# A change to a kernel

A Trainium2 kernel in raw Bass. Each change is traced through the code before it is run; then its result is given, and at the end why.

## The inputs

From the reference program:

~~~python
kernel_name = 'mk_prb_d2_jaxref_r8_67abf5'
~~~

The reference program's inputs, by name, type and shape:

~~~text
L0_attn_x_q: float32 [16, 256, 128]
L0_attn_w_q: float32 [16, 64, 128]
L0_attn_w_k: float32 [16, 64, 128]
L0_attn_w_v: float32 [16, 64, 128]
L0_attn_w_o: float32 [1024, 128]
L0_ffn_router_w: float32 [8, 128]
L0_ffn_w_gate: float32 [8, 128, 512]
L0_ffn_w_up: float32 [8, 128, 512]
L0_ffn_w_down: float32 [8, 512, 128]
L1_attn_Wq: float32 [128, 128]
L1_attn_Wk: float32 [128, 128]
L1_attn_Wv: float32 [256, 128]
L1_attn_Wg: float32 [256, 128]
L1_attn_Wo: float32 [128, 256]
L1_attn_gnorm_w: float32 [64]
L1_ffn_Wqkv: float32 [6, 128, 3072]
L1_ffn_q_scale: float32 [6, 64]
L1_ffn_k_scale: float32 [6, 64]
L1_ffn_Wo: float32 [6, 1024, 128]
L1_ffn_ln_g: float32 [6, 128]
L1_ffn_ln_b: float32 [6, 128]
L1_ffn_W1: float32 [6, 128, 682]
L1_ffn_b1: float32 [6, 682]
L1_ffn_W2: float32 [6, 341, 128]
L1_ffn_b2: float32 [6, 128]
~~~

## The kernel

This version passes the check below. Parts that the changes do not touch are left out, as marked.

~~~python
from contextlib import ExitStack
import numpy as np
import concourse.bass as bass
from concourse import mybir
F32 = mybir.dt.float32
BF16 = mybir.dt.bfloat16
ACT = mybir.ActivationFunctionType
ALU = mybir.AluOpType
AX = mybir.AxisListType
P = 128
SEQS, TOKENS, D = 16, 256, 128
BLOCKS = SEQS * TOKENS // P
BPS = TOKENS // P
# ... lines 14 to 16 left out
CONSTS = {}
# ... lines 18 to 54 left out
        bank = m.banks()
# ... lines 56 to 117 left out
def slice_of(name):
    at, n = CONSTS[name]
    return slice(at, at + n)
A_HEADS, A_DIM = 16, 64
A_CHUNKS = A_HEADS // 2
A_WIDE = A_HEADS * A_DIM
def causal_attention(nc, wq_dram, wk_dram, wv_dram, wo_dram, x1, xn_t, ident_f, ident_b, causal_b,
                     for_later):
    with ExitStack() as stack:
# ... lines 127 to 132 left out
        k_t = m.sb("k_t", [P, A_CHUNKS, TOKENS])
# ... lines 134 to 140 left out
        bank = m.banks()
        proj_bank, score_bank, turn_bank, out_bank = bank[0:2], bank[2:4], bank[4:6], bank[6:8]
        w_in, zeros_done = m.sem("w_in"), m.sem("zeros_done")
        xs_ready = m.sem("xs_ready")
# ... lines 145 to 161 left out
        def _(pool):
# ... lines 163 to 166 left out
            nc.gpsimd.tensor_copy(xs[:, :], xn_t[:, 0:TOKENS]).then_inc(xs_ready, 1)
            with pool.Fori(1, SEQS) as s:
                pool.wait_ge(v_psum, s * 4)
                nc.gpsimd.tensor_copy(xs[:, :], xn_t[:, bass.ds(s * TOKENS, TOKENS)]).then_inc(xs_ready, 1)
        @block.tensor
        def _(pe):
# ... lines 173 to 190 left out
            def job(s, ahead):
                for t in range(H + 3):
                    if t < H:
# ... lines 194 to 198 left out
                        nc.tensor.matmul(sc[:, 0:3 * P], ident_b[:, :], causal_b[:, :], start=True, stop=False)
                        nc.tensor.matmul(sc[:, 0:P], q[:, c, 0:P], k_t[:, c, 0:P], start=False, stop=False)
                        nc.tensor.matmul(sc[:, P:3 * P], q[:, c, P:TOKENS], k_t[:, c, :],
                                         start=False, stop=True).then_inc(scores_ready, 1)
                    elif ahead:
                        for c in range(3 * (t - H), min(3 * (t - H) + 3, C)):
                            if t == H and c == 0:
                                pe.wait_ge(xs_ready, s + 2)
                            project_qk(s + 1, c)
                    h = t - 2
                    if 0 <= h < H:
                        pe.wait_ge(probs_ready, s * H + h + 1)
                        pe.wait_ge(turned_sb, s * H + h)
                        for i, at in enumerate((0, P, 2 * P)):
                            last = nc.tensor.transpose(turn_bank[h % 2][:, i * P:(i + 1) * P],
                                                       probs[:, h % 4, at:at + P], ident_f)
# ... lines 215 to 241 left out
            pe.wait_ge(xs_ready, 1)
# ... lines 243 to 250 left out
        def copy_qk(copy, c, done):
# ... lines 252 to 254 left out
            copy(k_t[:, c, :], src[:, TOKENS:2 * TOKENS], 1.0).then_inc(done, 1)
# ... lines 256 to 346 left out
def mixture_of_experts(nc, router_dram, x1, xn_t, const, wg, wu, wd):
# ... lines 348 to 350 left out
    with ExitStack() as stack:
# ... lines 352 to 359 left out
        bank = m.banks()
        gate_bank, up_bank, down_bank, route_bank = bank[0:2], bank[2:4], bank[4:6], bank[6]
        rw_in, logits_psum, route, expo_done = m.sem("rw_in"), m.sem("logits_psum"), m.sem("route"), m.sem("expo_done")
        xs_ready, gate_psum, up_psum, gate_done = m.sem("xs_ready"), m.sem("gate_psum"), m.sem("up_psum"), m.sem("gate_done")
# ... lines 364 to 370 left out
        def _(pool):
            nc.gpsimd.tensor_copy(xs[:, :], xn_t[:, 0:TC * P]).then_inc(xs_ready, 1)
            with pool.Fori(1, CHUNKS) as n:
                pool.wait_ge(up_psum, n * E * FC)
                nc.gpsimd.tensor_copy(xs[:, :], xn_t[:, bass.ds(n * (TC * P), TC * P)]).then_inc(xs_ready, 1)
        @block.tensor
        def _(pe):
# ... lines 378 to 390 left out
            with pe.Fori(0, CHUNKS) as n:
                pe.wait_ge(xs_ready, n + 1)
# ... lines 393 to 477 left out
R_HEADS, R_DK, R_DV = 4, 32, 64
def retention_tables():
    half = R_DK // 2
# ... lines 481 to 497 left out
def retention(nc, wqkv_dram, wg_dram, wo_dram, gnorm_dram, x1, xn_t, const, eps):
    V_WIDE = R_HEADS * R_DV
    with ExitStack() as stack:
# ... lines 501 to 513 left out
        k_t = m.sb("k_t", [P, TOKENS])
# ... lines 515 to 523 left out
        bank = m.banks()
        w_in, zeroed = m.sem("w_in"), m.sem("zeroed")
        gate_psum, gate_done, xs_ready = m.sem("gate_psum"), m.sem("gate_done"), m.sem("xs_ready")
        qkv_psum, raw_ready, rot_steps, rot_ready = m.sem("qkv_psum"), m.sem("raw_ready"), m.sem("rot_steps"), m.sem("rot_ready")
# ... lines 528 to 542 left out
        def _(pool):
            nc.gpsimd.memset(q_t[:, :, :], 0.0).then_inc(zeroed, 1)
            cos = const[:, slice_of("ret_cos")].rearrange("p (b n) -> p b n", b=BPS)
            def job(s):
                pool.wait_ge(qkv_psum, s * BPS + 1)
                nc.gpsimd.tensor_copy(xs[:, :], xn_t[:, bass.ds(s * TOKENS, TOKENS)]).then_inc(xs_ready, 1)
                pool.wait_ge(raw_ready, BPS * (s + 1))
# ... lines 550 to 553 left out
        def _(pe):
# ... lines 555 to 565 left out
            with pe.Fori(0, SEQS) as s:
                pe.wait_ge(xs_ready, s + 1)
# ... lines 568 to 571 left out
                for half in range(2):
                    for b in range(BPS):
                        at = (half * BPS + b) * P
                        last = nc.tensor.transpose(bank[2][:, at:at + P], rot[:, b, half * P:(half + 1) * P], ident)
                last.then_inc(qk_turned, 1)
                pe.wait_ge(qk_sb, s + 1)
                for h in range(R_HEADS):
                    sc = bank[3 + h]
                    nc.tensor.matmul(sc[:, 0:TOKENS], k_t[:, 0:P], q_t[:, h, :], start=True, stop=True)
                    nc.tensor.matmul(sc[:, TOKENS:3 * P], k_t[:, P:TOKENS], q_t[:, h, P:TOKENS],
# ... lines 582 to 592 left out
                for b in range(BPS):
                    for c in range(2):
                        at = (b * 2 + c) * P
                        last = nc.tensor.transpose(bank[2][:, at:at + P],
# ... lines 597 to 605 left out
        def _(act):
# ... lines 607 to 610 left out
            with act.Fori(0, SEQS) as s:
                for b in range(BPS):
                    act.wait_ge(qkv_psum, s * BPS + b + 2)
                    nc.scalar.activation(raw[:, b, :], bank[b][:, 0:256], ACT.Copy)
                    nc.scalar.activation(v[:, b, :], bank[b][:, 256:512], ACT.Copy).then_inc(raw_ready, 1)
# ... lines 616 to 619 left out
                nc.scalar.activation(k_t[:, :], bank[2][:, TOKENS:2 * TOKENS], ACT.Copy).then_inc(qk_sb, 1)
# ... lines 621 to 630 left out
        def _(dve):
# ... lines 632 to 638 left out
            with dve.Fori(0, SEQS) as s:
                dve.wait_ge(raw_ready, BPS * (s + 1))
# ... lines 641 to 666 left out
LAYERS, HEADS, DIM, WINDOW = 6, 16, 64, 32
PAIRS = HEADS // 2
HIDDEN = 341
# ... lines 670 to 673 left out
def rotary_base():
    half = np.arange(0, DIM, 2, dtype=np.float32)
    inv_freq = (1.0 / np.float32(10000.0) ** (half / np.float32(DIM))).astype(np.float32)
    t = np.arange(TOKENS, dtype=np.float32)
    freqs = t[:, None] * inv_freq[None, :]
    base = ((half + np.float32(0.4 * DIM)) / np.float32(1.4 * DIM)).astype(np.float32)
    power = ((t - TOKENS // 2) / (WINDOW // 2)).astype(np.float32)
# ... lines 681 to 686 left out
def band_masks():
    i, j = np.arange(P)[:, None], np.arange(P)[None, :]
    own = np.where((j <= i) & (i - j <= WINDOW), 0.0, MASKED)
    before = np.where(i <= j[:, 0:WINDOW], 0.0, MASKED)
    return {"band": np.tile(own, (1, 4)), "band_prev": np.tile(before, (1, HEADS))}
def transformer(nc, t, y_t, const, ident_f, ident_b, eps):
    with ExitStack() as stack:
        m = Memory(nc, stack, "tr")
        wqkv = m.sb("wqkv", [P, 3 * HEADS * DIM])
# ... lines 696 to 703 left out
        band_b, prev_b = m.sb("band_b", [P, 4 * P], BF16), m.sb("prev_b", [P, 512], BF16)
# ... lines 705 to 710 left out
        q_even, q_odd, k_t = (m.sb(n, [P, PAIRS, TOKENS]) for n in ("q_even", "q_odd", "k_t"))
        v = m.sb("v", [P, BPS, HEADS * DIM])
        top, top_prev, neg_top = m.sb("top", [P, 8, 4]), m.sb("top_prev", [WINDOW, 4, 4]), m.sb("neg_top", [P, 8, 4])
        sums, sum_prev, inv = m.sb("sums", [P, 8, 4]), m.sb("sum_prev", [WINDOW, 4, 4]), m.sb("inv", [P, 8, 4])
        probs = m.sb("probs", [P, 4, 4, P])
        arg_prev = m.sb("arg_prev", [WINDOW, 4, 4, WINDOW])
        probs_prev = m.sb("probs_prev", [WINDOW, 4, 4, WINDOW])
        probs_t = m.sb("probs_t", [P, 2, 4 * P])
        probs_prev_t = m.sb("probs_prev_t", [P, 4, 4 * WINDOW])
        o_t = m.sb("o_t", [P, PAIRS, TOKENS])
        xf, centred, sq_f, ln_var, rstd_f, scaled, xn_f = (m.sb(n, [P, TOKENS]) for n in (
            "xf", "centred", "sq_f", "ln_var", "rstd_f", "scaled", "xn_f"))
        gelu = m.sb("gelu", [P, 3, TOKENS])
        hid = m.sb("hid", [P, 3, TOKENS])
        bank = m.banks()
        unit_bank, v_bank, score_bank, q_turn_bank, p_turn_bank, out_bank, misc_bank = (
            bank[0], bank[1], bank[2:4], bank[4], bank[5], bank[6], bank[7])
        w1_bank = (bank[1], bank[0], bank[1])
        S = {n: m.sem(n) for n in (
            "const_done", "zeroed", "wqkv_in", "wo_in", "ffn_in", "scales_in", "table_done",
            "xs_ready", "unit_psum", "raw_ready", "part1_done", "norm2_done", "ln_n_done", "inv_norm_done",
            "part2_done", "rot_done", "k_scaled", "unit_turned", "q_even_sb", "q_odd_sb", "k_sb",
            "v_psum", "v_sb", "prev_psum", "scores_psum", "top_done", "top_joined", "neg_top_done", "exp_done",
            "arg_scaled", "arg_ready", "exp_prev_done", "sum_prev_done", "sums_joined", "inv_done",
            "prev_normed", "prev_turned", "probs_ready", "turned", "turned_sb", "out_psum", "o_sb", "wo_psum", "y_added",
            "xf_ready", "mean_psum", "centred_done", "sq_f_done", "var_psum", "ln_var_done", "rstd_f_done",
            "scaled_done", "xn_f_done", "w1_psum", "gelu_done", "hid_done", "w2_psum", "ffn_added")}
        block = stack.enter_context(nc.Block())
        K = 8
        def jobs(eng, body, ffn_alone, layer_start):
            with eng.Fori(0, LAYERS) as layer:
                layer_start(layer)
                body(layer, 0, layer * SEQS, False, True)
                with eng.Fori(1, SEQS - 1) as s:
                    body(layer, s, layer * SEQS + s, True, True)
                body(layer, SEQS - 1, layer * SEQS + SEQS - 1, True, False)
                ffn_alone(layer * SEQS + SEQS - 1)
# ... lines 748 to 758 stand in the diff
        def _(sp):
            def load(layer):
                sp.wait_ge(S["v_psum"], layer * (4 * SEQS) + 3)
                sp.dma_start(wqkv[:, :], t["tr_qkv"][bass.ds(layer, 1), :, :].rearrange("o p n -> p (o n)")).then_inc(S["wqkv_in"], 16)
                sp.wait_ge(S["table_done"], layer + 1)
                sp.dma_start(qk_scales[:, :], t["tr_scales"][bass.ds(layer, 1), :].partition_broadcast(P).rearrange("p o n -> p (o n)")
                             ).then_inc(S["scales_in"], 16)
                sp.wait_ge(S["wo_psum"], layer * SEQS + 1)
                sp.dma_start(wo[:, :, :], t["tr_o"][bass.ds(layer, 1), :, :].rearrange("o (c p) f -> p (o c) f", p=P)).then_inc(S["wo_in"], 16)
                sp.wait_ge(S["ffn_added"], layer * SEQS + 1)
                sp.dma_start(w1[:, :], t["tr_w1"][bass.ds(layer, 1), :, :].rearrange("o p n -> p (o n)")).then_inc(S["ffn_in"], 16)
                for c, rows in enumerate(H_ROWS):
                    sp.dma_start(w2[0:rows, c, :], t["tr_w2"][bass.ds(layer, 1), c * P:c * P + rows, :].rearrange("o p n -> p (o n)")
                                 ).then_inc(S["ffn_in"], 16)
                sp.dma_start(vec[:, :], t["tr_vec"][bass.ds(layer, 1), :, :].rearrange("o p n -> p (o n)")).then_inc(S["ffn_in"], 16)
            with sp.Fori(0, LAYERS) as layer:
                load(layer)
        @block.gpsimd
        def _(pool):
            g = nc.gpsimd
            g.memset(ones[:, :], 1.0 / D).then_inc(S["zeroed"], 1)
            pool.wait_ge(S["zeroed"], 1)
            g.memset(xs[:, :, :], 0.0).then_inc(S["zeroed"], 1)
            pool.wait_ge(S["zeroed"], 2)
            g.memset(xf[:, :], 0.0).then_inc(S["zeroed"], 1)
            pool.wait_ge(S["zeroed"], 3)
            g.memset(q_even[:, :, :], 0.0).then_inc(S["zeroed"], 1)
            pool.wait_ge(S["zeroed"], 4)
            g.memset(q_odd[:, :, :], 0.0).then_inc(S["zeroed"], 1)
            pool.wait_ge(S["zeroed"], 5)
# ... lines 789 to 795 left out
            def products_written(pairs, extra=0):
                pool.wait_ge(S["part1_done"], 2 * pairs + extra)
                pool.wait_ge(S["k_scaled"], pairs)
            def load_xs(s, J, b):
                pool.wait_ge(S["v_psum"], 4 * J + 2 * b + 1)
                carry_wait()
                g.tensor_copy(xs[0:h, b, :], y_t[0:h, bass.ds(s * TOKENS + b * P, P)]).then_inc(S["xs_ready"], 1)
                if b == 0:
                    g.tensor_copy(xs[h:D, 0, 1:P], y_t[h:D, bass.ds(s * TOKENS, P - 1)]).then_inc(S["xs_ready"], 1)
                else:
                    g.tensor_copy(xs[h:D, 1, :], y_t[h:D, bass.ds(s * TOKENS + P - 1, P)]).then_inc(S["xs_ready"], 1)
                pool.wait_ge(S["xs_ready"], 4 * J + 2 * b + 2)
            def unit(U, b, u):
                kind = u % 2
                pool.wait_ge(S["raw_ready"], U + 1)
                pool.wait_ge(S["rot_done"], U + 1)
                src = raw[:, u % 2, :].rearrange("p (n d) -> p n d", d=DIM)
                cos = table[:, b, 2 * kind, :].unsqueeze(1).broadcast_to([P, 8, DIM])
                g.tensor_tensor(part1[:, u % 2, :].rearrange("p (n d) -> p n d", d=DIM), src, cos, ALU.mult).then_inc(S["part1_done"], 1)
            def scale_k(U, b, u):
                pool.wait_ge(S["rot_done"], U + 3)
                pool.wait_ge(S["inv_norm_done"], U + 1)
                r = rot[:, u, :].rearrange("p (n d) -> p n d", d=DIM)
                g.tensor_tensor(r, r, norm2[:, b, u, :].unsqueeze(2).broadcast_to([P, 8, DIM]), ALU.mult).then_inc(S["k_scaled"], 1)
            def load_xf(s, J):
                pool.wait_ge(S["centred_done"], J + 1)
                pool.wait_ge(S["y_added"], J + 1)
                carry_wait()
                g.tensor_copy(xf[0:h, :], y_t[0:h, bass.ds(s * TOKENS, TOKENS)]).then_inc(S["xf_ready"], 1)
                g.tensor_copy(xf[h:D, 1:TOKENS], y_t[h:D, bass.ds(s * TOKENS, TOKENS - 1)]).then_inc(S["xf_ready"], 1)
                pool.wait_ge(S["xf_ready"], 2 * J + 2)
# ... lines 827 to 842 stand in the diff
                J = layer * SEQS
                pool.wait_ge(S["ffn_added"], J + 1)
                load_xs(0, J, 0)
# ... lines 846 to 853 stand in the diff
                products_written(4 * F + 4)
                load_xf(SEQS - 1, F)
            jobs(pool, body, ffn_alone, layer_start)
        @block.tensor
        def _(pe):
            mm = nc.tensor.matmul
            def unit_project(U, b, u, first=False):
                if not first:
                    pe.wait_ge(S["raw_ready"], U)
                half = u // 2
                at = (u % 2) * HEADS * DIM + half * 512
                mm(unit_bank[:, :], xs[:, b, :], wqkv[:, at:at + 512], start=True, stop=True).then_inc(S["unit_psum"], 1)
            def unit_turn(U, b, u, J_unit):
                if u % 2:
                    pe.wait_ge(S["k_scaled"], 4 * J_unit + 2 * b + u // 2 + 1)
                else:
                    pe.wait_ge(S["rot_done"], U + 3)
                if u % 2:
                    pe.wait_ge(S["q_even_sb"], 4 * J_unit + 2 * b + u // 2 + 2)
                    pe.wait_ge(S["q_odd_sb"], 4 * J_unit + 2 * b + u // 2 + 2)
                else:
                    pe.wait_ge(S["k_sb"], 4 * J_unit + 2 * b + u // 2 + 1)
                for i in range(4):
                    last = nc.tensor.transpose(q_turn_bank[:, i * P:(i + 1) * P], rot[:, u, i * P:(i + 1) * P], ident_f)
                last.then_inc(S["unit_turned"], 1)
            def v_project(J, u):
                b, half = u // 2, u % 2
                if u:
                    pe.wait_ge(S["v_sb"], 4 * J + u)
                at = 2 * HEADS * DIM + half * 512
                mm(v_bank[:, :], xs[:, b, :], wqkv[:, at:at + 512], start=True, stop=True).then_inc(S["v_psum"], 1)
            def scores(J, k, has_ffn):
                b, g4 = k // 4, k % 4
                if k % 2 == 0:
                    n = 4 * J + 2 * b + g4 // 2 + 1 + 1
                    pe.wait_ge(S["q_even_sb"], n)
                    pe.wait_ge(S["q_odd_sb"], n)
                    pe.wait_ge(S["k_sb"], n)
                if k == 4:
                    if has_ffn:
                        pe.wait_ge(S["ln_var_done"], J)
                    else:
                        pe.wait_ge(S["ffn_added"], J + 1)
                if k in (4, 6):
                    scores_before(k // 2 - 2)
                pe.wait_ge(S["exp_done"], K * J + k - 1 + 2)
                sc = score_bank[k % 2]
                mm(sc[:, :], ident_b[:, :], band_b[:, :], start=True, stop=False)
                for i in range(4):
                    h = 4 * g4 + i
                    q = (q_even, q_odd)[h % 2]
                    tok = slice(b * P, (b + 1) * P)
                    last = mm(sc[:, i * P:(i + 1) * P], q[:, h // 2, tok], k_t[:, h // 2, tok], start=False, stop=i == 3)
                last.then_inc(S["scores_psum"], 1)
            def scores_before(half):
                at = half * 8 * WINDOW
                mm(misc_bank[0:WINDOW, at:at + 8 * WINDOW], ident_b[:, 0:WINDOW], prev_b[:, at:at + 8 * WINDOW], start=True, stop=False)
                for h in range(8 * half, 8 * half + 8):
                    q = (q_even, q_odd)[h % 2]
                    last = mm(misc_bank[0:WINDOW, h * WINDOW:(h + 1) * WINDOW], q[:, h // 2, P:P + WINDOW],
                              k_t[:, h // 2, P - WINDOW:P], start=False, stop=h == 8 * half + 7)
                last.then_inc(S["prev_psum"], 1)
            def turn_probs(J, k):
                pe.wait_ge(S["probs_ready"], K * J + k + 1)
                pe.wait_ge(S["turned_sb"], K * J + k + 1)
                for i in range(4):
                    last = nc.tensor.transpose(p_turn_bank[:, i * P:(i + 1) * P], probs[:, k % 4, i, :], ident_f)
                last.then_inc(S["turned"], 1)
            def outputs(J, k):
                b, g4 = k // 4, k % 4
                if k % 2 == 0:
                    pe.wait_ge(S["o_sb"], 4 * J + k // 2 + 1)
                    pe.wait_ge(S["v_sb"], 4 * J + 2 * b + (k % 4) // 2 + 1)
                pe.wait_ge(S["turned_sb"], K * J + k + 2)
                if b:
                    pe.wait_ge(S["prev_turned"], 4 * J + k - 4 + 1)
                for i in range(4):
                    h = 4 * g4 + i
                    rows = slice(h % 2 * DIM, (h % 2 + 1) * DIM)
                    at = (h // 2 % 4) * P
                    hd = slice(h * DIM, (h + 1) * DIM)
                    last = mm(out_bank[rows, at:at + P], v[:, b, hd], probs_t[:, k % 2, i * P:(i + 1) * P], start=True, stop=b == 0)
                    if b:
                        last = mm(out_bank[rows, at:at + WINDOW], v[P - WINDOW:P, 0, hd],
                                  probs_prev_t[P - WINDOW:P, g4, i * WINDOW:(i + 1) * WINDOW], start=False, stop=True)
                last.then_inc(S["out_psum"], 1)
            def project_out(J):
                pe.wait_ge(S["o_sb"], 4 * J + 4 + 1)
                pe.wait_ge(S["ffn_added"], J + 1)
                for c in range(PAIRS):
                    last = mm(misc_bank[:, 0:TOKENS], wo[:, c, :], o_t[:, c, :], start=c == 0, stop=c == PAIRS - 1)
                last.then_inc(S["wo_psum"], 1)
            def ffn_mean(F):
                pe.wait_ge(S["xf_ready"], 2 * F + 2)
                mm(misc_bank[:, 0:TOKENS], ones[:, :], xf[:, :], start=True, stop=True).then_inc(S["mean_psum"], 1)
            def ffn_var(F):
                pe.wait_ge(S["sq_f_done"], F + 1)
                mm(misc_bank[:, 0:TOKENS], ones[:, :], sq_f[:, :], start=True, stop=True).then_inc(S["var_psum"], 1)
            def ffn_w1(F, c):
                rows = H_ROWS[c]
                if c == 0:
                    pe.wait_ge(S["xn_f_done"], F + 1)
                if c == 2:
                    pe.wait_ge(S["hid_done"], 3 * F + 1)
                for i in range(2):
                    at = i * HIDDEN + c * P
                    last = mm(w1_bank[c][0:rows, i * TOKENS:(i + 1) * TOKENS], w1[:, at:at + rows], xn_f[:, :], start=True, stop=True)
                last.then_inc(S["w1_psum"], 1)
            def ffn_w2(F):
                pe.wait_ge(S["hid_done"], 3 * F + 3)
                for c, rows in enumerate(H_ROWS):
# ... lines 965 to 972 stand in the diff
                for k in range(K + 3):
                    if k < K:
                        scores(J, k, has_ffn)
                    if 2 <= k < K + 2:
                        turn_probs(J, k - 2)
                    if k == 3 and has_ffn:
                        ffn_var(J - 1)
                    if k < 4:
# ... lines 981 to 991 stand in the diff
                    if k >= 3:
                        outputs(J, k - 3)
                    if k == K + 1 and has_ffn:
                        ffn_w1(J - 1, 2)
                    if has_unit(k + 1, has_next):
                        next_unit(k + 1, J)
                    if k == K - 1 and has_ffn:
                        pe.wait_ge(S["v_sb"], 4 * J + 4)
                        ffn_w1(J - 1, 0)
                    if k == 1 and has_ffn:
                        ffn_mean(J - 1)
            def layer_start(layer):
# ... lines 1004 to 1011 stand in the diff
                plain_wait(pe)
                pe.wait_ge(S["wo_in"], 16 * (layer + 1))
                pe.wait_ge(S["ffn_in"], 16 * 5 * (layer + 1))
            def ffn_alone(F):
                project_out(F)
                ffn_mean(F)
                ffn_var(F)
                for c in range(3):
                    ffn_w1(F, c)
                ffn_w2(F)
                plain_wait(pe)
                pe.wait_ge(S["ffn_added"], F + 2)
            pe.sem_inc(S["v_psum"], 3)
            pe.sem_inc(S["wo_psum"], 1)
            pe.wait_ge(S["const_done"], 2)
            pe.wait_ge(S["zeroed"], 7)
            jobs(pe, body, ffn_alone, layer_start)
        @block.scalar
        def _(act):
            a = nc.scalar.activation
            def unit_copy(U, b, u):
                act.wait_ge(S["unit_psum"], U + 1)
                act.wait_ge(S["rot_done"], U + 1)
                a(raw[:, u % 2, :], unit_bank[:, :], ACT.Copy)
                a(sq[:, u % 2, :], unit_bank[:, :], ACT.Square).then_inc(S["raw_ready"], 1)
            def unit_norm(U, b, u):
                act.wait_ge(S["norm2_done"], 2 * U + 2)
                a(ln_n[:, u % 2, :], norm2[:, b, u, :], ACT.Ln, scale=2.0 ** 16).then_inc(S["ln_n_done"], 1)
                act.wait_ge(S["ln_n_done"], U + 1)
                a(norm2[:, b, u, :], ln_n[:, u % 2, :], ACT.Exp, scale=-0.5, bias=ln_q[:, u % 2:u % 2 + 1]).then_inc(S["inv_norm_done"], 1)
            def unit_out(U, b, u):
                act.wait_ge(S["unit_turned"], U + 1 + 4)
                src = q_turn_bank[:, :].rearrange("p (c t) -> p c t", t=P)
                pairs, tok = slice(u // 2 * 4, u // 2 * 4 + 4), slice(b * P, (b + 1) * P)
                if u % 2:
                    a(k_t[:, pairs, tok], src, ACT.Copy).then_inc(S["k_sb"], 1)
                else:
                    a(q_even[0:DIM, pairs, tok], src[0:DIM], ACT.Copy).then_inc(S["q_even_sb"], 1)
            def v_copy(J, u):
                act.wait_ge(S["v_psum"], 4 * J + u + 1 + 3)
                b, half = u // 2, u % 2
                a(v[:, b, half * 512:(half + 1) * 512], v_bank[:, :], ACT.Copy).then_inc(S["v_sb"], 1)
            def exps(J, k):
                b, g4 = k // 4, k % 4
                act.wait_ge(S["neg_top_done"], K * J + k + 1)
                for i in range(4):
                    h = 4 * g4 + i
# ... lines 1059 to 1062 left out
                if b:
                    act.wait_ge(S["arg_ready"], 4 * J + g4 + 1)
                    a(probs_prev[:, g4, :, :], arg_prev[:, g4, :, :], ACT.Exp).then_inc(S["exp_prev_done"], 1)
            def turned_copy(J, k):
                act.wait_ge(S["turned"], K * J + k + 1)
# ... lines 1068 to 1071 left out
            def ffn_rstd(F):
                act.wait_ge(S["var_psum"], F + 1)
                a(ln_var[:, :], misc_bank[:, 0:TOKENS], ACT.Ln, bias=eps[:, 0:1]).then_inc(S["ln_var_done"], 1)
                act.wait_ge(S["ln_var_done"], F + 1)
                a(rstd_f[:, :], ln_var[:, :], ACT.Exp, scale=-0.5).then_inc(S["rstd_f_done"], 1)
            def ffn_gelu(F, c):
                rows = H_ROWS[c]
                act.wait_ge(S["w1_psum"], 3 * F + c + 1)
                a(gelu[0:rows, c, :], w1_bank[c][0:rows, TOKENS:2 * TOKENS], ACT.Gelu,
                  bias=vec[0:rows, VEC["b_gate"] + c:VEC["b_gate"] + c + 1]).then_inc(S["gelu_done"], 1)
            def body(layer, s, J, has_ffn, has_next):
                for k in range(K + 2):
                    if has_unit(k, has_next):
                        unit_copy(*units_of(k, J))
                    if k >= 2:
                        turned_copy(J, k - 2)
                    if has_unit(k - 1, has_next):
                        unit_norm(*units_of(k - 1, J))
                    if k < K:
                        exps(J, k)
                    if k < 4:
                        v_copy(J, k)
                    if k == 2 and has_ffn:
                        ffn_square(J - 1)
                    if k == 3 and has_ffn:
                        ffn_rstd(J - 1)
                    if has_unit(k - 2, has_next):
                        unit_out(*units_of(k - 2, J))
                    if k == K and has_ffn:
                        ffn_gelu(J - 1, 0)
                        ffn_gelu(J - 1, 1)
                    if k == K + 1 and has_ffn:
                        ffn_gelu(J - 1, 2)
# ... lines 1105 to 1114 stand in the diff
            def ffn_alone(F):
                ffn_square(F)
                ffn_rstd(F)
                for c in range(3):
                    ffn_gelu(F, c)
                nc.scalar.preload_act_table_set(LN_EXP)
            nc.scalar.preload_act_table_set(LN_EXP)
            act.sem_inc(S["exp_done"], 2)
            act.sem_inc(S["turned_sb"], 1)
            act.sem_inc(S["k_sb"], 1)
            act.sem_inc(S["q_even_sb"], 1)
            act.wait_ge(S["zeroed"], 7)
            jobs(act, body, ffn_alone, layer_start)
        @block.vector
        def _(dve):
            w = nc.vector
            hd = DIM // 2
            def unit_rotate(U, b, u):
                kind, slot = u % 2, u % 2
                dve.wait_ge(S["raw_ready"], U + 1)
                w.tensor_reduce(norm2[:, b, u, :], sq[:, slot, :].rearrange("p (n d) -> p n d", d=DIM), AX.X, ALU.add
                                ).then_inc(S["norm2_done"], 1)
                src = raw[:, slot, :].rearrange("p (n two d) -> p two n d", two=2, d=hd)
                dst = part2[:, slot, :].rearrange("p (n two d) -> p two n d", two=2, d=hd)
                for o in range(2):
                    sin = table[:, b, 2 * kind + 1, o * hd:(o + 1) * hd].unsqueeze(1).broadcast_to([P, 8, hd])
                    last = w.tensor_tensor(dst[:, o], src[:, 1 - o], sin, ALU.mult)
                last.then_inc(S["part2_done"], 1)
                dve.wait_ge(S["norm2_done"], 2 * U + 1)
                w.tensor_scalar(norm2[:, b, u, :], norm2[:, b, u, :], 1e-24, None, ALU.max).then_inc(S["norm2_done"], 1)
                dve.wait_ge(S["part2_done"], U + 1)
                dve.wait_ge(S["part1_done"], U + 1)
                dve.wait_ge(S["unit_turned"], U + 1)
                w.tensor_tensor(rot[:, u, :], part1[:, slot, :], part2[:, slot, :], ALU.add).then_inc(S["rot_done"], 1)
            def unit_out(U, b, u):
                if u % 2 == 0:
                    dve.wait_ge(S["unit_turned"], U + 1 + 4)
                    src = q_turn_bank[:, :].rearrange("p (c t) -> p c t", t=P)
                    w.tensor_copy(q_odd[DIM:P, u // 2 * 4:u // 2 * 4 + 4, b * P:(b + 1) * P], src[DIM:P]).then_inc(S["q_odd_sb"], 1)
            def maxima(J, k):
                b, g4 = k // 4, k % 4
                dve.wait_ge(S["scores_psum"], K * J + k + 1)
                last = w.tensor_reduce(top[:, k, :], score_bank[k % 2][:, :].rearrange("p (n j) -> p n j", j=P), AX.X, ALU.max)
                if b:
                    dve.wait_ge(S["prev_psum"], 2 * J + g4 // 2 + 1)
                    before = misc_bank[0:WINDOW, g4 * P:(g4 + 1) * P].rearrange("p (n j) -> p n j", j=WINDOW)
                    last = w.tensor_reduce(top_prev[:, g4, :], before, AX.X, ALU.max)
                last.then_inc(S["top_done"], 1)
                dve.wait_ge(S["top_done"], K * J + k + 1)
                if b:
                    w.tensor_tensor(top[0:WINDOW, k, :], top[0:WINDOW, k, :], top_prev[:, g4, :], ALU.max).then_inc(S["top_joined"], 1)
                    dve.wait_ge(S["top_joined"], 4 * J + g4 + 1)
                inv_q = norm2[:, b, g4 // 2 * 2, g4 % 2 * 4:g4 % 2 * 4 + 4]
                w.scalar_tensor_tensor(neg_top[:, k, :], top[:, k, :], -1.0, inv_q, ALU.mult, ALU.mult).then_inc(S["neg_top_done"], 1)
                if b:
                    w.tensor_tensor(arg_prev[:, g4, :, :], before, inv_q[0:WINDOW].unsqueeze(2).broadcast_to([WINDOW, 4, WINDOW]),
                                    ALU.mult).then_inc(S["arg_scaled"], 1)
                    dve.wait_ge(S["arg_scaled"], 4 * J + g4 + 1 + 1)
                    dve.wait_ge(S["neg_top_done"], K * J + k + 1)
                    w.tensor_tensor(arg_prev[:, g4, :, :], arg_prev[:, g4, :, :],
                                    neg_top[0:WINDOW, k, :].unsqueeze(2).broadcast_to([WINDOW, 4, WINDOW]), ALU.add).then_inc(S["arg_ready"], 1)
            def normalise_probs(J, k):
                b, g4 = k // 4, k % 4
                dve.wait_ge(S["exp_done"], K * J + k + 1 + 2)
                if b:
                    dve.wait_ge(S["exp_prev_done"], 4 * J + g4 + 1)
                    w.tensor_reduce(sum_prev[:, g4, :], probs_prev[:, g4, :, :], AX.X, ALU.add).then_inc(S["sum_prev_done"], 1)
                    dve.wait_ge(S["sum_prev_done"], 4 * J + g4 + 1)
                    w.tensor_tensor(sums[0:WINDOW, k, :], sums[0:WINDOW, k, :], sum_prev[:, g4, :], ALU.add).then_inc(S["sums_joined"], 1)
                    dve.wait_ge(S["sums_joined"], 4 * J + g4 + 1)
                w.reciprocal(inv[:, k, :], sums[:, k, :]).then_inc(S["inv_done"], 1)
                dve.wait_ge(S["inv_done"], K * J + k + 1)
                w.tensor_tensor(probs[:, k % 4, :, :], probs[:, k % 4, :, :], inv[:, k, :].unsqueeze(2).broadcast_to([P, 4, P]),
                                ALU.mult).then_inc(S["probs_ready"], 1)
                if b:
                    w.tensor_tensor(probs_prev[:, g4, :, :], probs_prev[:, g4, :, :],
                                    inv[0:WINDOW, k, :].unsqueeze(2).broadcast_to([WINDOW, 4, WINDOW]), ALU.mult).then_inc(S["prev_normed"], 1)
                    dve.wait_ge(S["prev_normed"], 4 * J + g4 + 1)
                    w.transpose(probs_prev_t[P - WINDOW:P, g4, :], probs_prev[:, g4, :, :].rearrange("p n j -> p (n j)")).then_inc(S["prev_turned"], 1)
            def out_copy(J, f):
                dve.wait_ge(S["out_psum"], K * J + 2 * f + 2)
                b, half = f // 2, f % 2
                w.tensor_copy(o_t[:, 4 * half:4 * half + 4, b * P:(b + 1) * P], out_bank[:, :].rearrange("p (c t) -> p c t", t=P)
                              ).then_inc(S["o_sb"], 1)
            def residual(s, J):
                dve.wait_ge(S["wo_psum"], J + 2)
                dst = y_tokens(s, 0, TOKENS)
                w.tensor_tensor(dst, misc_bank[:, 0:TOKENS], dst, ALU.add).then_inc(S["y_added"], 1)
            def ffn_centre(F):
                dve.wait_ge(S["mean_psum"], F + 1)
                w.tensor_tensor(centred[:, :], xf[:, :], misc_bank[:, 0:TOKENS], ALU.subtract).then_inc(S["centred_done"], 1)
# ... lines 1206 to 1216 left out
            def ffn_add(s, F):
                dve.wait_ge(S["w2_psum"], F + 1)
                dst = y_tokens(s, 0, TOKENS)
                w.scalar_tensor_tensor(dst, misc_bank[:, 0:TOKENS], vec[:, VEC["b2"]:VEC["b2"] + 1], dst, ALU.add, ALU.add
                                       ).then_inc(S["ffn_added"], 1)
            def body(layer, s, J, has_ffn, has_next):
                for k in range(K + 3):
                    if k < K:
                        maxima(J, k)
                    if 1 <= k <= K:
                        normalise_probs(J, k - 1)
                    if k == 0 and has_ffn:
                        residual(s - 1, J - 1)
                    if k == 2 and has_ffn:
                        ffn_centre(J - 1)
                    if has_unit(k, has_next):
                        unit_rotate(*units_of(k, J))
                    if has_unit(k - 2, has_next):
                        unit_out(*units_of(k - 2, J))
                    if k == 4 and has_ffn:
                        ffn_norm(J - 1)
                    if k == K and has_ffn:
                        ffn_hidden(J - 1, 0)
                        ffn_hidden(J - 1, 1)
                    if k == K + 1 and has_ffn:
                        ffn_hidden(J - 1, 2)
                    if k == K + 2 and has_ffn:
                        ffn_add(s - 1, J - 1)
                    if k >= 4 and k % 2 == 0:
                        out_copy(J, (k - 4) // 2)
            def layer_start(layer):
                J = layer * SEQS
                dve.wait_ge(S["scales_in"], 16 * (layer + 1))
                for b in range(BPS):
                    base = const[:, slice_of("rotary")].rearrange("p (b n) -> p b n", b=BPS)[:, b, :]
# ... lines 1252 to 1259 stand in the diff
                dve.wait_ge(S["ffn_in"], 16 * 5 * (layer + 1))
            def ffn_alone(F):
                residual(SEQS - 1, F)
                ffn_centre(F)
                ffn_norm(F)
                for c in range(3):
                    ffn_hidden(F, c)
                ffn_add(SEQS - 1, F)
            w.tensor_copy(band_b[:, :], const[:, slice_of("band")]).then_inc(S["const_done"], 1)
            w.tensor_copy(prev_b[:, :], const[:, slice_of("band_prev")]).then_inc(S["const_done"], 1)
            for name, n in (("rot_done", 2), ("unit_turned", 4), ("q_odd_sb", 1), ("o_sb", 1), ("table_done", 1),
                            ("ffn_added", 1), ("centred_done", 1), ("arg_scaled", 1)):
                dve.sem_inc(S[name], n)
            dve.wait_ge(S["zeroed"], 7)
            jobs(dve, body, ffn_alone, layer_start)
def add_transposed(nc, x1, y_t, ident):
    with ExitStack() as stack:
        m = Memory(nc, stack, "last")
        bank = m.banks()
        turned, added = m.sem("turned"), m.sem("added")
        block = stack.enter_context(nc.Block())
        @block.tensor
        def _(pe):
            for k in range(BLOCKS):
                last = nc.tensor.transpose(bank[k // 4][:, k % 4 * P:(k % 4 + 1) * P], y_t[:, k * P:(k + 1) * P], ident)
                if k % 4 == 3:
                    last.then_inc(turned, 1)
        @block.vector
        def _(dve):
            for q in range(8):
# ... lines 1290 to 1302 left out
def program(nc, t, out):
    with ExitStack() as stack:
# ... lines 1305 to 1309 left out
        ident_b = m.sb("ident_b", [P, P], BF16)
        ident_f = const[:, slice_of("ident")]
        with ExitStack() as first_layer:
# ... lines 1313 to 1316 left out
            normalise(nc, "norm0", x1, xn_t, const, eps, t["x"], t["const"], ((ident_b, "ident"), (causal_b, "causal")))
            causal_attention(nc, t["wq"], t["wk"], t["wv"], t["wo"], x1, xn_t, ident_f, ident_b, causal_b,
# ... lines 1319 to 1323 left out
        transformer(nc, t, xn_t, const, ident_f, ident_b, eps)
# ... lines 1325 to 1355 left out
~~~

## The check

Each version is built for the chip and then run in the instruction-level simulator with its race detector on. The run must end, and the outputs must be finite and agree with the reference within bounds. A version can fail by a data race, a semaphore race, a deadlock, NaN or inf, wrong values, a read of memory that it has not written, or a refusal by the build. The simulator fills memory that was never written with NaN and refuses most reads of bytes that still belong to an earlier tile.

## Change 1, to the kernel above

~~~diff
--- before.py
+++ after.py
@@ -748,11 +748,11 @@
         def plain_wait(eng):
             eng.wait_ge(S["zeroed"], 7)
         def units_of(slot, J):
-            return (8 * J + 4 + slot, 1, slot) if slot < 4 else (8 * J + 4 + slot, 0, slot - 4)
+            return 8 * J + 5 + slot, 1 if slot < 3 or slot == 7 else 0, (slot + 1) % 4
         def has_unit(slot, has_next):
-            return 0 <= slot < (K if has_next else 4)
+            return 0 <= slot < (K if has_next else 3)
         def first_unit(u, J):
-            return 8 * J + u, 0, u
+            return 8 * J + u, u // 4, u % 4
         def y_tokens(s, start, n):
             return y_t[:, bass.ds(s * TOKENS + start, n)]
         @block.sync
@@ -827,16 +827,16 @@
             def body(layer, s, J, has_ffn, has_next):
                 for slot in range(K + 1):
                     if slot == 1 and has_ffn:
-                        products_written(4 * J + 2, 1)
+                        products_written(4 * J + 2, 2)
                         load_xf(s - 1, J - 1)
                     if slot == 2 and has_next:
-                        products_written(4 * J + 2, 2)
+                        products_written(4 * J + 3, 1)
                         load_xs(s + 1, J + 1, 0)
                     if has_unit(slot, has_next):
                         unit(*units_of(slot, J))
-                    if slot % 2 == 0 and has_unit(slot - 1, has_next):
+                    if slot % 2 and has_unit(slot - 1, has_next):
                         scale_k(*units_of(slot - 1, J))
-                    if slot == 5 and has_next:
+                    if slot == 4 and has_next:
                         products_written(4 * J + 4, 2)
                         load_xs(s + 1, J + 1, 1)
             def layer_start(layer):
@@ -846,8 +846,7 @@
                 load_xs(0, J, 1)
                 pool.wait_ge(S["table_done"], layer + 2)
                 for u in range(5):
-                    if u < 4:
-                        unit(*first_unit(u, J))
+                    unit(*first_unit(u, J))
                     if u in (2, 4):
                         scale_k(*first_unit(u - 1, J))
             def ffn_alone(F):
@@ -965,8 +964,8 @@
                     last = mm(misc_bank[:, 0:TOKENS], w2[0:rows, c, :], hid[0:rows, c, :], start=c == 0, stop=c == 2)
                 last.then_inc(S["w2_psum"], 1)
             def next_unit(k, J):
-                if k % 4 == 0:
-                    pe.wait_ge(S["xs_ready"], 4 * J + 4 + k // 2)
+                if k in (3, 7):
+                    pe.wait_ge(S["xs_ready"], 4 * J + (6 if k == 3 else 8))
                 unit_project(*units_of(k, J))
             def body(layer, s, J, has_ffn, has_next):
                 next_unit(0, J)
@@ -981,11 +980,11 @@
                         v_project(J, k)
                     if has_unit(k - 2, has_next):
                         U, b, u = units_of(k - 2, J)
-                        unit_turn(U, b, u, J if k - 2 < 4 else J + 1)
+                        unit_turn(U, b, u, J if k - 2 < 3 else J + 1)
                     if k == 0 and has_ffn:
                         project_out(J - 1)
                     if k == K and has_ffn:
-                        pe.wait_ge(S["raw_ready"], 8 * J + (12 if has_next else 8))
+                        pe.wait_ge(S["raw_ready"], 8 * J + (13 if has_next else 8))
                         ffn_w1(J - 1, 1)
                     if k == K + 2 and has_ffn:
                         ffn_w2(J - 1)
@@ -1004,8 +1003,8 @@
                 J = layer * SEQS
                 pe.wait_ge(S["wqkv_in"], 16 * (layer + 1))
                 pe.wait_ge(S["xs_ready"], 4 * J + 4)
-                for u in range(6):
-                    if u < 4:
+                for u in range(7):
+                    if u < 5:
                         unit_project(*first_unit(u, J), first=u == 0)
                     if u >= 2:
                         unit_turn(*first_unit(u - 2, J), J)
@@ -1105,10 +1104,10 @@
                         nc.scalar.preload_act_table_set(LN_EXP)
             def layer_start(layer):
                 J = layer * SEQS
-                for u in range(6):
-                    if u < 4:
+                for u in range(7):
+                    if u < 5:
                         unit_copy(*first_unit(u, J))
-                    if 1 <= u <= 4:
+                    if 1 <= u <= 5:
                         unit_norm(*first_unit(u - 1, J))
                     if u >= 2:
                         unit_out(*first_unit(u - 2, J))
@@ -1252,8 +1251,8 @@
                     last = w.tensor_tensor(table[:, b, :, :].rearrange("p a d -> p (a d)"), base, qk_scales[:, :], ALU.mult)
                 last.then_inc(S["table_done"], 1)
                 dve.wait_ge(S["table_done"], layer + 2)
-                for u in range(6):
-                    if u < 4:
+                for u in range(7):
+                    if u < 5:
                         unit_rotate(*first_unit(u, J))
                     if u >= 2:
                         unit_out(*first_unit(u - 2, J))
~~~

### Trace

1. Hunks, in order.
 - `units_of`, `has_unit`, `first_unit`: the slot-to-unit map moves by one. Slots 0..7 give U = 8J+5..8J+12, `b` = 1,1,1,0,0,0,0,1 and `u` = 1,2,3,0,1,2,3,0. The last sequence has 3 slots.
 - Pool `body`: new `products_written` counts, `scale_k` on odd slots, the second `load_xs` at slot 4.
 - Pool `layer_start`: five units.
 - PE `next_unit`: `xs_ready` waits at slots 3 and 7.
 - PE `body`: `J_unit` split at 3, `raw_ready` wait 13 or 8.
 - PE, ACT and DVE `layer_start`: range 7, five units.
 - Buffers: xs, raw, sq, part1, part2, rot, norm2, q_even, q_odd, k_t. Banks: 0 (unit) and 4 (q turn).

2. Does numbering stay continuous? `layer_start` does U=8J..8J+4, where `first_unit(4)` is (8J+4, 1, 0). A body adds 8J+5..8J+12, and 8J+12 is unit 4 of J+1. The next body starts at 8J+13. The last body adds 8J+5..8J+7, so the total is 8J+8, which is the next layer's base. U and `u` keep one parity (8J+5 with u=1), so the two-deep raw, sq, part1, part2 and ln_n slots alternate. Continuous.

3. Are the Pool counts reachable at their place? At body entry `part1_done` is 8J+5 and `k_scaled` is 4J+2 (`layer_start` scales units 1 and 3).
 - Slot 1 wants 8J+6 and 4J+2; slot 0's unit gives 8J+6.
 - `scale_k` of slot 0 follows at slot 1. Slot 2 wants 8J+7 and 4J+3, both issued.
 - Slot 3 scales slot 2. Slot 4, after its unit, wants 8J+10 and 4J+4: five units and two scales, exact.
 - Slots 5 and 7 scale units 4 and 6. The end is 8J+13 and 4J+6, which is 4(J+1)+2.
 - The last body scales at slots 1 and 3, giving 8J+8 and 4J+4, which `ffn_alone` wants.
 Every scaled unit has odd `u`. No count asks for work issued later on Pool.

4. Is xs overwritten while read, or read early? `load_xs(s+1,J+1,0)` waits `v_psum` 4J+5; with the initial 3 this is `v_project(J,1)`. Earlier b=0 projections precede it on PE. `load_xs(...,1)` waits 4J+7, which is `v_project(J,3)` at k=3; the last b=1 projection of J is slot 2, issued at k=1. The Trainium skill (tensor engine page) says matmuls start and complete in program order, so that count covers slot 2. On the read side, slot 3 waits `xs_ready` 4J+6 (b=0 loaded) and slot 7 waits 4J+8 (b=1 loaded). Slot 0 of the next body has no wait now, but slot 7 already passed 4(J+1)+4 on the same engine; for the first body `layer_start` waits 4J+4. Both directions are covered.

5. Do the turn waits match the shifted order on bank 4?
 - Slot 0 (b1,u1,J): `k_scaled` 4J+3, `q_even_sb` and `q_odd_sb` 4J+4. With initial 1 that is 4J+3 q units, the last being u0,b1 from slot 7 or unit 4 of `layer_start`.
 - Slot 1 (b1,u2): `k_sb` 4J+4, slot 0 copied.
 - Slot 3 (b0,u0,J+1): `k_sb` 4J+5, all four k units of J.
 - Slot 4: `k_scaled` 4J+5, q 4J+6, slot 3 copied.
 - Slot 7 (b1,u0,J+1): `k_sb` 4J+7, both b=0 k units of J+1.
 Each wait names the previous bank user's copy.

6. Slot 7 now writes q for b=1 of J+1 during body J. Are the old values still needed? `q_even` and `q_odd` pairs 0:4, tokens P:2P, are read by `scores(J,4)`, `scores(J,5)` and `scores_before(0)` at k=4. The copy waits for the transpose at PE k=9, behind all of them. For k_t, slot 4 overwrites pairs 0:4, tokens 0:P after PE k=6, while `scores_before(0)` ran at k=4. Slot 6 overwrites pairs 4:8 after PE k=8, while `scores_before(1)` ran at k=6, earlier in PE order. q b=0 slots 3 and 5 turn at k=5 and 7, after scores 0..3. No overwrite comes early.

7. norm2 is single per (b,u), and the rewrites are one slot earlier or newly inside body J. norm2[:,1,0] is rewritten by DVE at k=7; `maxima` reads it at k=4,5, and its own waits on `arg_scaled` and `neg_top_done` cover those reads. The ACT `exps` lines 1059 to 1062 are left out; if they read it, DVE k=7 has passed `normalise_probs(J,6)` and so `exp_done` for k=6, and `raw_ready` of slot 7 also sits behind `exps(J,5)`. norm2[:,0,0] is rewritten at k=3, after `exp_done` for k=2, with last use k=1. norm2[:,0,2] is rewritten at k=5, with last use k=3. For fresh reads, `maxima(J,4)` needs slot 7's `unit_norm` (ACT k=8). ACT then does `unit_out` at k=9, `scores(J,4)` waits that `q_even_sb` through n=4J+4, and DVE waits `scores_psum`. The chain holds.

8. Do scores see finished operands? `scores(J,0)` and `scores(J,2)` want n=4J+2 and 4J+3: b=0 units, copied in the previous body at ACT k=5..8. `scores(J,4)` wants 4J+4: k from slot 0, copied at k=2. `scores(J,6)` wants 4J+5: slots 1 and 2, copied at k=3 and 4. In time, and b matches the token half.

9. Can the engines wait in a ring?
 - PE k=1 `ffn_mean` needs `load_xf` (Pool slot 1), which needs part1 of slot 0 and `y_added` from DVE k=0, which needs `project_out` at PE k=0.
 - PE k=2 turns slot 0, now a k unit. It needs `scale_k` at Pool slot 1, hence raw of slot 1 (PE project at k=0) and `unit_norm` at ACT k=1.
 - PE k=2 then projects slot 3, needing Pool slot 2's load, which needs `v_project(J,1)` at k=1.
 - PE k=4 turns slot 2 through Pool slot 3, needing raw of slot 3, projected at PE k=2.
 - Pool slot 4's load needs PE k=3; PE k=6 projects slot 7.
 - PE k=8 turns slot 6, needing Pool slot 7 with raw of slot 7 from ACT k=7.
 Every dependence points backward.

10. Layer start: PE u=4 projects unit 4 with `raw_ready` 8J+4. DVE rotates it on `unit_turned` 8J+5, which with initial 4 is unit 0, turned at PE u=2. Turn of unit 3 at u=5 needs `scale_k` at Pool u=4, after part1 of unit 4. Turn of unit 4 at u=6 wants `k_sb` 4J+3, from ACT `unit_out(3)` at u=5. ACT norms 0..4 and outs 0..4 match. xs b=1 is present. No ring.

11. Bank 0 is shared with `ffn_w1(...,1)`. The wait 8J+13 is exactly all copies through slot 7, and 8J+8 in the last body. Slot 0 of the next body writes bank 0 after `ffn_w2` waited `hid_done` 3F+3. Reloading wqkv waits the last `v_project(J,3)` at k=3, behind slot 2's projection at k=1. The table is rewritten only after DVE's rotates saw every `part1_done`. Closed.

12. `carry_wait` (lines 789 to 795) is left out, and its effect on the moved load cannot be read. The moved load reads tokens of s+1, while `residual` and `ffn_add` in that body write tokens of s-1.

13. Weighing: no fault was found. The riskiest new access is slot 7's rewrite of q and norm2 for b=1 within body J. It is closed by the PE order of `unit_turn` at k=9 behind `scores(J,5)` and by the `exp_done` wait in `normalise_probs`. The forecast is a pass, with the remaining doubt in the left-out lines.

Verdict before the run: it passes the check (chance of passing: 90 in 100).

### Result

The version failed with a data race.

~~~text
PsumBankConflict: PSUM bank conflict (core 0): PE WRITE(tr_bank7) and the earlier DVE READ(tr_bank7) both use PSUM bank 7, partitions 0-31, and nothing orders them: the earlier instruction is DVE instruction #2685 and engine PE is only synchronized with DVE instructions through #2683.
Prior Instruction I-6077 : DVE TensorReduce wait:S[tr_prev_psum]>=R[DVE_tmp_6034] out=[dt.float32@tr_top_prev_set+4:[[16, 32], [1, 4]]] in=[dt.float32@tr_bank7_set+128:[[512, 32], [32, 4], [1, 32]]] op=AluOpType.max axis=AxisListType.X  update:S[tr_top_done]++1
Current Instruction I-4150 :  PE Matmult wait:S[tr_k_sb]>=R[PE_tmp_4097] out=[dt.float32@tr_bank7_set+256:[[512, 32], [1, 256]]] in=[dt.bfloat16@tr_prev_b_set+256:[[512, 128], [1, 256]], dt.bfloat16@main_ident_b_set:[[128, 128], [1, 32]]] start_tensor_calc=True stop_tensor_calc=False tile_size=(128, 32) tile_position=(0, 0) 
~~~

## Trying a fix

The message sets PE's matmul at `tr_bank7_set+256`, the first of `scores_before(1)` in `scores(J, 6)`, against DVE #2685, the `top_prev` reduce of `maxima(J, 5)` at +128. PE knows DVE only through #2683. Of the waits ahead of the call, only `k_sb` >= 4J+5 could order it. Before the change slot 3 gave that count, copied by ACT at k=5 after `exps(J, 5)`, which waits `arg_ready` 4J+2. The new `units_of` gives it to slot 2, copied at k=4 after `exps(J, 4)`. A repair must cover both reads of `before`, the later being the `arg_scaled` product. With its initial 1 that is 4J+3. Waiting there keeps the new unit order. `scores_before(0)` and `project_out` have waits of their own, `ln_var_done` or `ffn_added`, and `o_sb`.

~~~diff
--- before.py
+++ after.py
@@ -894,4 +894,6 @@
                     else:
                         pe.wait_ge(S["ffn_added"], J + 1)
+                if k == 6:
+                    pe.wait_ge(S["arg_scaled"], 4 * J + 3)
                 if k in (4, 6):
                     scores_before(k // 2 - 2)
~~~

The counted product follows the named reduce on DVE, so both reads of bank 7 end before `scores_before(1)` writes. The next increment of `arg_scaled` waits for `scores_psum` of k=6, so it is ordered after this wait. No ring is seen: `maxima(J, 5)` needs `scores(J, 5)`, and DVE's rotate of slot 4 needs its projection at PE k=3. The remaining risk is another ordering that the old unit positions supplied unseen, perhaps through left-out lines. Chance of passing: 85 in 100.

The patched version passed the check.

The run confirms that ordering `scores_before(1)` after the `arg_scaled` product clears the report and that the added wait closes no ring in the simulator; the patched version was not run on a chip. It is a cure: the count 4J+3 covers both reads of `before` in `maxima(J, 5)` and none later. The change stays whole. The matmuls of `scores(J, 6)` also queue behind that wait, as they did behind the `k_sb` count before the change. The printed code shows no second place to mend.

## Why change 1 failed

The deciding rule is in the Trainium skill, on its PSUM page: a PE write and a DVE read in one bank and one 32-partition quadrant at the same time collide, disjoint columns included. The write to columns 256 to 511 therefore needed order against a read at offset 128, though they share no byte.

Before the change these lines were protected only in passing, by ACT's program order: the copy that completed the `k_sb` count stood behind `exps(J, 5)`. A chip would be harmed whenever the two overlap.

The trace in hindsight. Step 8 held the deciding fact and closed on operands only: "slots 1 and 2, copied at k=3 and 4. In time". It assumed that an earlier copy can only help, without asking what else the wait on `k_sb` had been ordering.

Step 6 cited "`scores_before(1)` ran at k=6" for its reads of `k_t`, never for its write. Step 1 listed banks 0 and 4 only, step 11 covered, of the banks, only bank 0, and no step took up the accesses to `misc_bank` as a hazard.

The printed code shows the gap. `scores_before(k // 2 - 2)` writes `misc_bank[0:WINDOW, ...]` at k=4 and 6, and `maxima` reads `misc_bank[0:WINDOW, ...]` for k=4 to 7. ACT's body puts `exps(J, k)` before `unit_out(*units_of(k - 2, J))`, so a k copy that moves one slot earlier also proves one group less.

Step 13's claim that no fault was found falls with this. The recounted unit numbers and counts of steps 2 to 5 stand, and the patched version keeps them all.

To carry over. When a schedule change makes a semaphore reach the same count at an earlier slot, list every access after each wait on it, PSUM bank writes included, and recheck which accesses of other engines that count used to imply were finished.
